# A change to a kernel

A Trainium2 kernel in raw Bass. Each change is traced through the code before it is run; then its result is given, and at the end why.

## The inputs

From the reference program:

~~~python
kernel_name = 'mk_vit_tower_cls_d4_tok_img1024_r4_e944b1'
~~~

The reference program's inputs, by name, type and shape:

~~~text
x: float32 [8, 256, 256, 1]
cls_tok: float32 [1, 1, 256]
L0_tok_Wa: float32 [1024, 1]
L0_tok_ba: float32 [1]
L0_tok_Wd1: float32 [3072, 3]
L0_tok_bd1: float32 [3]
L0_tok_Wd2: float32 [12288, 3]
L0_tok_bd2: float32 [3]
L0_tok_Wd3: float32 [49152, 3]
L0_tok_bd3: float32 [3]
L0_attn_Wk: float32 [64, 256]
L0_attn_Wv: float32 [64, 256]
L0_attn_Wq: float32 [64, 256]
L0_attn_Wg: float32 [1, 256]
L0_attn_bg: float32 [1]
L0_attn_Wo: float32 [256, 64]
L0_ffn_norm_scale: float32 [256]
L0_ffn_w_router: float32 [8, 256]
L0_ffn_w_up: float32 [8, 1024, 256]
L0_ffn_w_down: float32 [8, 256, 512]
L1_attn_Wq_down: float32 [256, 1024]
L1_attn_Wk_down: float32 [256, 1024]
L1_attn_Wv_down: float32 [256, 1024]
L1_attn_Wq_up_c: float32 [64, 8]
L1_attn_Wq_up_e: float32 [64, 8]
L1_attn_Wk_up_c: float32 [64, 8]
L1_attn_Wk_up_e: float32 [64, 8]
L1_attn_Wv_up: float32 [64, 16]
L1_attn_Wc: float32 [256, 256]
L1_ffn_w_router: float32 [16, 256]
L1_ffn_gate_up_proj: float32 [16, 256, 1024]
L1_ffn_down_proj: float32 [16, 512, 256]
L1_ffn_w_gate: float32 [512, 256]
L1_ffn_w_up: float32 [512, 256]
L1_ffn_w_down: float32 [256, 512]
L2_attn_Win_f: float32 [1024, 256]
L2_attn_convw_f: float32 [512, 4]
L2_attn_convb_f: float32 [512]
L2_attn_Wx_f: float32 [80, 512]
L2_attn_Wdt_f: float32 [512, 16]
L2_attn_bdt_f: float32 [512]
L2_attn_Alog_f: float32 [512, 32]
L2_attn_Dp_f: float32 [512]
L2_attn_Wout_f: float32 [256, 512]
L2_attn_ln_g_f: float32 [256]
L2_attn_ln_b_f: float32 [256]
L2_attn_Win_b: float32 [1024, 256]
L2_attn_convw_b: float32 [512, 4]
L2_attn_convb_b: float32 [512]
L2_attn_Wx_b: float32 [80, 512]
L2_attn_Wdt_b: float32 [512, 16]
L2_attn_bdt_b: float32 [512]
L2_attn_Alog_b: float32 [512, 32]
L2_attn_Dp_b: float32 [512]
L2_attn_Wout_b: float32 [256, 512]
L2_attn_ln_g_b: float32 [256]
L2_attn_ln_b_b: float32 [256]
L2_attn_Wfuse: float32 [256, 512]
L2_attn_bfuse: float32 [256]
L2_ffn_gate_w: float32 [8, 256]
L2_ffn_down_w: float32 [8, 64, 256]
L2_ffn_down_b: float32 [8, 64]
L2_ffn_up_w: float32 [8, 256, 64]
L2_ffn_up_b: float32 [8, 256]
L3_attn_W_Q: float32 [256, 256]
L3_attn_W_K: float32 [256, 256]
L3_attn_W_V: float32 [256, 256]
L3_attn_W_K_prime: float32 [256, 256]
L3_attn_W_O: float32 [256, 256]
L3_attn_alpha: float32 []
L3_ffn_router_w: float32 [32, 256]
L3_ffn_router_b: float32 [32]
L3_ffn_weights1: float32 [32, 256, 64]
L3_ffn_bias1: float32 [32, 64]
L3_ffn_weights2: float32 [32, 64, 256]
L3_ffn_bias2: float32 [32, 256]
~~~

## The kernel

This version passes the check below. Parts that the changes do not touch are left out, as marked.

~~~python
from contextlib import ExitStack
import numpy as np
import concourse.bass as bass
from concourse import mybir
F32 = mybir.dt.float32
BF16 = mybir.dt.bfloat16
U32 = mybir.dt.uint32
ALU = mybir.AluOpType
ACT = mybir.ActivationFunctionType
AX = mybir.AxisListType.X
P = 128
B = 8
D = 256
C = D // P
IMG = 256
T = IMG + 1
TP = 3 * P
BANK = 512
NEG = -1.0e30
# ... lines 20 to 24 left out
def signal(nc, ctx, name):
    return ctx.enter_context(nc.semaphore(name))
class Link:
    def __init__(self, eng, sem):
        self.eng, self.sem, self.i, self.per, self.k, self.done = eng, sem, None, 0, 0, 0
    def __call__(self, ins):
        ins.then_inc(self.sem, 1)
        self.k += 1
        at = self.done + self.k
        self.eng.wait_ge(self.sem, at if self.i is None else self.i * self.per + at)
    def enter(self, i, per):
        self.done, self.k, self.i, self.per = self.done + self.k, 0, i, per
    def leave(self, rounds):
        assert self.k == self.per, (self.k, self.per)
        self.done, self.k, self.i = self.done + rounds * self.per, 0, None
def settle(eng, k):
    eng.sem_inc(k.passed, 1)
# ... lines 42 to 69 left out
def section_tokens(nc, k, img, wa, wd, tok_b):
    rows = [IMG >> l for l in range(4)]
    cols = [8 >> l for l in range(4)]
    BB = 2
    G = 32
    with ExitStack() as ctx:
        sb = lambda name, shape: ctx.enter_context(nc.sbuf_tensor("tok_" + name, shape, F32))
# ... lines 77 to 85 left out
        bias = sb("bias", [P, 10])
        part = sb("part", [P, 20])
        lg = sb("lg", [P, 20])
        ex = sb("ex", [P, 20])
        mx = sb("mx", [P, 6])
# ... lines 91 to 97 left out
        with nc.Block() as block:
# ... lines 99 to 122 left out
            def _(dve):
# ... lines 124 to 132 left out
                src = pix
                for l in (1, 2, 3):
# ... lines 135 to 148 left out
                    src = low[l]
                dve.wait_ge(w_in, 16 * 17)
# ... lines 151 to 173 left out
                nc.vector.tensor_tensor(lg3, lg3, mx[:].unsqueeze(2).broadcast_to([P, 6, 3]), ALU.subtract).then_inc(logits, 1)
# ... lines 175 to 188 left out
                for l in (3, 2, 1):
                    R, N = cols[l], rows[l]
                    for bb in range(BB):
                        L0, L1 = lo[:, bb, 0:R, 0:2 * N:2], lo[:, bb, 0:R, 1:2 * N:2]
                        H0, H1 = hi[:, bb, 0:R, 0:2 * N:2], hi[:, bb, 0:R, 1:2 * N:2]
                        nc.vector.tensor_tensor(L0, low[l][:, bb], det[l][:, bb, 0], ALU.add)
                        nc.vector.tensor_tensor(L1, low[l][:, bb], det[l][:, bb, 0], ALU.subtract)
                        nc.vector.tensor_tensor(H0, det[l][:, bb, 1], det[l][:, bb, 2], ALU.add)
                        last = nc.vector.tensor_tensor(H1, det[l][:, bb, 1], det[l][:, bb, 2], ALU.subtract)
                    link(last)
                    dst = low[l - 1] if l > 1 else pix
                    for bb in range(BB):
                        L, Hh = lo[:, bb, 0:R, 0:2 * N], hi[:, bb, 0:R, 0:2 * N]
                        nc.vector.tensor_tensor(dst[:, bb, 0::2, :], L, Hh, ALU.add)
                        last = nc.vector.tensor_tensor(dst[:, bb, 1::2, :], L, Hh, ALU.subtract)
                        if l == 1:
                            last.then_inc(rec_done, 1)
                    if l > 1:
                        link(last)
                        link(nc.vector.tensor_scalar_mul(dst[:], dst[:], 0.5))
# ... lines 209 to 215 stand in the diff
            for c in range(C):
                ins = nc.tensor.matmul(ps[:, 0, 0:T], k.mean[:], k.h[:, c, i:i + 1, :], start=(c == 0), stop=(c == C - 1))
            ins.then_inc(k.ln_mean, 1)
        def variance(i):
            pe.wait_ge(k.ln_sqd, i + 1)
            if i:
                pe.wait_ge(k.ln_log, i)
            for c in range(C):
                ins = nc.tensor.matmul(ps[:, 1, 0:T], k.mean[:], sq[i % 2][:, c, :], start=(c == 0), stop=(c == C - 1))
            ins.then_inc(k.ln_var, 1)
        mean(0)
        for i in range(B):
# ... lines 228 to 233 stand in the diff
            act.wait_ge(k.ln_cent, i + 1)
            if i >= 2:
                act.wait_ge(k.ln_var, i - 1)
            nc.scalar.activation(sq[i % 2][:], k.x[:, :, i, :], ACT.Square).then_inc(k.ln_sqd, 1)
        def root(i):
            act.wait_ge(k.ln_var, i + 1)
            if i:
                act.wait_ge(k.ln_free, i + 1)
            nc.scalar.activation(rstd[:], ps[:, 1, 0:T], ACT.Ln, bias=k.eps[:, 0:1]).then_inc(k.ln_log, 1)
            act.wait_ge(k.ln_log, i + 1)
            nc.scalar.activation(rstd[:], rstd[:], ACT.Exp, scale=-0.5).then_inc(k.ln_std, 1)
        square(0)
        for i in range(B):
# ... lines 247 to 253 stand in the diff
        def normalize(i):
            dve.wait_ge(k.ln_std, i + 1)
            nc.vector.tensor_tensor(k.x[:, :, i, :], k.x[:, :, i, :], rstd[:].unsqueeze(1).broadcast_to([P, C, T]), ALU.mult).then_inc(k.ln_free, 1)
        dve.sem_inc(k.ln_free, 1)
        center(0)
        for i in range(B):
# ... lines 260 to 391 stand in the diff
RING, NB, NE = 3, 6, 4
def attention_slots(A, fold):
    n = {}
    def use(*key):
        n[key] = len(n)
    if fold:
        for m in range(3):
            for c in range(C):
                use("fold", m, c)
    for u in range(-2, U + 2):
        i, g = u // G, u % G
        for a in range(A):
            for jp in range(2):
                if 0 <= u + 1 < U:
                    use("s1", u + 1, a, jp)
# ... lines 407 to 431 left out
def section_attention(nc, k, tag, causal, scale, con, w_q, w_k, w_v, w_o, fold=None, rope=None, w_k2=None, alpha=None):
    A = 2 if w_k2 is not None else 1
    QS = 2 if rope else 1
    MR = 24 if rope else 16
    SW = 384 if causal else 512
    with ExitStack() as ctx:
        sb = lambda name, shape, dt=F32: ctx.enter_context(nc.sbuf_tensor(tag + "_" + name, shape, dt))
        ps = lambda name, shape: ctx.enter_context(nc.psum_tensor(tag + "_" + name, shape, F32))
        wq, wk = sb("wq", [P, QS, C, G * P]), sb("wk", [P, A, C, G * P])
        wv, wo = sb("wv", [P, C, D]), sb("wo", [P, G, D])
# ... lines 442 to 448 left out
        ex = sb("ex", [P, NE, 2, SW])
        pl = sb("pl", [HEADS, 2, A, 256])
# ... lines 451 to 467 left out
        ln_tensor, ln_scalar, ln_vector = layer_norm(nc, k, None)
# ... lines 469 to 569 left out
                def project(u):
                    i, g = u // G, u % G
                    cols = slice(g * P, g * P + P)
                    dst = take("q", u)
                    for r in range(QS):
                        for c in range(C):
                            ins = nc.tensor.matmul(dst[:, r, 0:T], wq[:, r, c, cols], k.x[:, c, i, :], start=(c == 0), stop=(c == C - 1))
                    given(ins)
                    dst = take("k", u)
                    for a in range(A):
                        for c in range(C):
                            ins = nc.tensor.matmul(dst[:, a, 0:T], wk[:, a, c, cols], k.x[:, c, i, :], start=(c == 0), stop=(c == C - 1))
                    given(ins)
                    if g == 0:
                        dst = take("v", i)
                        for t in range(2):
                            for c in range(C):
                                nc.tensor.matmul(dst[:, 0, t * D:t * D + D], k.x[:, c, i, t * P:t * P + P], wv[:, c, :], start=(c == 0), stop=(c == C - 1))
                        pe.wait_ge(s["xl_in"], i + 1)
                        for c in range(C):
                            ins = nc.tensor.matmul(dst[0:HEADS, 1, 0:D], xl[:, i % 2, c, :], wv[:, c, :], start=(c == 0), stop=(c == C - 1))
                        given(ins)
# ... lines 592 to 700 left out
                def outward(i):
                    dst = take("w", i)
                    read_out(pe, "le", i)
                    pe.wait_ge(s["og_in"], (i + 1) * G)
                    for c in range(C):
                        for g in range(G):
                            ins = nc.tensor.matmul(dst[:, c, 0:T], wo[:, g, c * P:c * P + P], og[:, i % 2, g, :], start=(g == 0), stop=(g == G - 1))
                    given(ins)
# ... lines 709 to 758 left out
                def weigh(u, a, jp):
                    ua = u * A + a
                    done(act, "s2", u, a, jp)
                    if ua >= 2:
                        act.wait_ge(s["av_done"], ua - 1)
                    released(nc.scalar.activation(ex[:, (ua * 2 + 1 - jp) % NE], bank("s2", u, a, jp)[:, :, 0:SW], ACT.Exp, scale=scale), "s2", u, a, jp)
# ... lines 765 to 920 left out
                def add(i):
                    done(dve, "w", i)
                    released(nc.vector.tensor_tensor(k.h[:, :, i, :], k.h[:, :, i, :], bank("w", i)[:, :, 0:T], ALU.add), "w", i)
# ... lines 924 to 949 left out
DI, NS_, RK, KC = 512, 32, 16, 4
DJ = DI // P
NQ_ = 8
QN = NS_ // NQ_
TU = T + KC - 1
def section_mamba(nc, k, con, dirs, bfuse):
    with ExitStack() as ctx:
        sb = lambda name, shape, dt=F32: ctx.enter_context(nc.sbuf_tensor("ssm_" + name, shape, dt))
        ps = lambda name, shape: ctx.enter_context(nc.psum_tensor("ssm_" + name, shape, F32))
        w_in, w_x = sb("win", [P, C, 2 * DI]), sb("wx", [P, DJ, 2 * NS_ + RK])
        w_dt = sb("wdt", [2 * NS_ + RK, DI])
        w_out, w_fu = sb("wout", [P, DJ, D]), sb("wfu", [P, C, D])
        cols = sb("cols", [P, DJ, KC + 3])
# ... lines 963 to 967 left out
        part = sb("part", [2 * NS_, 2, T], BF16)
# ... lines 969 to 976 left out
        py = ps("py", [P, 2, BANK])
# ... lines 978 to 982 left out
        ln_tensor, ln_scalar, ln_vector = layer_norm(nc, k, None)
# ... lines 984 to 993 left out
            def link(ins):
                n[0] += 1
                assert n[0] <= per
                ins.then_inc(sem, 1)
                eng.wait_ge(sem, i * per + n[0])
            return link
        for d, w in enumerate(dirs):
            n_w = 9 + (d == 0)
            with nc.Block() as block:
# ... lines 1003 to 1018 left out
                        nc.gpsimd.tensor_copy(dst, k.x[:, :, bass.ds(i, 1), :].rearrange("p c o t -> p c (o t)")).then_inc(s["x_in"], 1)
# ... lines 1020 to 1075 left out
                    def project(i, n):
                        pe.wait_ge(s["proj_free"], Turn(i, 8, 2)(n - 1))
                        for c in range(C):
                            ins = nc.tensor.matmul(pm[:, n % 2, 0:T], w_in[:, c, n * P:n * P + P], k.xb[:, c, 0:T], start=(c == 0), stop=(c == C - 1))
                        ins.then_inc(s["proj_done"], 1)
# ... lines 1081 to 1112 left out
                    def outward(i, v, m):
                        if m == 0:
                            pe.wait_ge(s["ys_done"], Turn(i, DJ, 2)(DJ))
                        c = m // 2
                        for j in (2 * (m % 2), 2 * (m % 2) + 1):
                            ins = nc.tensor.matmul(pm[:, c, 0:T], w_out[:, j, c * P:c * P + P], zs2[:, v, j, :], start=(j == 0), stop=(j == DJ - 1))
                        if m == 3:
                            ins.then_inc(s["o_done"], 1)
# ... lines 1121 to 1190 left out
                def _(act):
# ... lines 1192 to 1256 left out
                    def body(i, v, before, after):
                        for n in range(NCH):
# ... lines 1259 to 1263 left out
                            for m in range(NQ_):
                                st = q * NQ_ + m
# ... lines 1266 to 1289 left out
                def _(dve):
# ... lines 1291 to 1300 left out
                    dve.sem_inc(s["y_free"], 2)
                    dve.sem_inc(s["ys_done"], 2)
                    def split(i, m):
                        r = slice(0, 2 * NS_)
                        dve.wait_ge(s["split_a"], 2 * i + m + 1)
                        nc.vector.tensor_tensor(pm[r, 0, 0:T], pm[r, 0, 0:T], part[:, m, :], ALU.subtract).then_inc(s["split_d"], 1)
                    def out_chunk(i, v, j):
                        dve.wait_ge(s["y_free"], Turn(i, NCH, 2)((j + 1) * QN))
                        nc.vector.scalar_tensor_tensor(out=py[:, j % 2, 0:T], in0=uc2[:, v, j, :], scalar=cols[:, j, KC + 2:KC + 3], in1=py[:, j % 2, 0:T], op0=ALU.mult, op1=ALU.add).then_inc(s["main_link"], 1)
                        dve.wait_ge(s["main_link"], Turn(i, DJ)(j + 1))
                        nc.vector.tensor_tensor(zs2[:, v, j, :], zs2[:, v, j, :], py[:, j % 2, 0:T], ALU.mult).then_inc(s["ys_done"], 1)
                    def tail(i, step):
                        if step == 0:
                            dve.wait_ge(s["t_done"], i + 1)
                            nc.vector.tensor_tensor(k.ln_cen[:], k.ln_sq[:], pm[:, 0, 0:T].unsqueeze(1).broadcast_to([P, C, T]), ALU.subtract).then_inc(s["cent"], 1)
                        if step == 1:
                            dve.wait_ge(s["std"], i + 1)
                            nc.vector.tensor_tensor(k.ln_cen[:], k.ln_cen[:], pm[:, 1, 0:T].unsqueeze(1).broadcast_to([P, C, T]), ALU.mult).then_inc(s["scaled"], 1)
                        if step == 2:
                            dve.wait_ge(s["f_done"], i + 1)
                            for c in range(C):
                                hb = k.h[:, c, bass.ds(i, 1), :].rearrange("p o t -> p (o t)")
# ... lines 1323 to 1327 left out
                    def body(i, v, before, after):
                        for n in range(NCH):
# ... lines 1330 to 1333 left out
                            for m in range(4):
                                b2 = pb[:, 2 * (m % 2):2 * (m % 2) + 2, 0:T]
                                dve.wait_ge(s["b_done"], Turn(i, SUB)(4 * n + m + 1))
                                nc.vector.tensor_tensor(b2, b2, dtu2[:, v, j:j + 1, :].broadcast_to([P, 2, T]), ALU.mult).then_inc(s["b_set"], 1)
# ... lines 1338 to 1351 left out
                    split(0, 0)
                    split(0, 1)
# ... lines 1354 to 1358 left out
def section_adapters(nc, k, w_g, w_d, b_d, w_u, b_u):
    E, BN = 8, 64
    HC = E * BN // P
    with ExitStack() as ctx:
        sb = lambda name, shape, dt=F32: ctx.enter_context(nc.sbuf_tensor("ada_" + name, shape, dt))
        ps = lambda name, shape: ctx.enter_context(nc.psum_tensor("ada_" + name, shape, F32))
        wg, wd, wu = sb("wg", [P, C, E]), sb("wd", [P, C, E * BN]), sb("wu", [P, HC, D])
# ... lines 1366 to 1384 stand in the diff
            def _(sp):
                for dst, src in ((wg[:], w_g), (wd[:], w_d), (wu[:], w_u), (bd[:], b_d), (bu[:], b_u), (iota[:], k.iota[0:E].partition_broadcast(P))):
# ... lines 1387 to 1486 stand in the diff
def chunk_width(m):
    return min(P, NTOK - m * P)
def section_sparse(nc, k, tag, E, top, w_router, w_up, w_down, b_router=None, scale=None, shared=False):
    K = 2 if top == "softmax2" else 1
    rms = top == "softmax2"
    glu = top != "one"
    NBLK = (K * NTOK + E * (P - 1)) // P
    HID = 512
    J = HID // P
    WR, XR, YR, GR = (3, 4, 3, 4) if glu else (6, 6, 4, 4)
    EH = E // 2 if E > 16 else E
    with ExitStack() as ctx:
        sb = lambda name, shape, dt=F32: ctx.enter_context(nc.sbuf_tensor(tag + "_" + name, shape, dt))
        ps = lambda name, shape: ctx.enter_context(nc.psum_tensor(tag + "_" + name, shape, F32))
        w_r, rb, sc = sb("wr", [P, C, E]), sb("rb", [P, E]), sb("sc", [P, C])
        iota = sb("iota", [P, 48])
# ... lines 1503 to 1507 left out
        lg, wk = sb("lg", [P, NCK, E]), sb("wk", [P, NCK, E])
        hot = sb("hot", [P, K, NCK, E])
        hotb = sb("hotb", [P, E, NCK], BF16)
        mx, st, gt = sb("mx", [P, 2, NCK]), sb("st", [P, NCK]), sb("gt", [P, 3, NCK])
# ... lines 1512 to 1519 left out
        if glu:
            up, down = sb("up", [P, WR, C, 2 * HID]), sb("down", [P, WR, J, D])
            act_g, hid, ht = sb("actg", [P, HID]), sb("hid", [P, 2, HID]), sb("ht", [P, J, P])
        else:
            wt, ht = sb("wt", [P, WR, 2 * 64 + D + 1]), sb("ht", [64 + 1, 2, P])
# ... lines 1525 to 1529 left out
        pl = k.ln_ps
# ... lines 1531 to 1536 left out
        wsem = [signal(nc, ctx, tag + "_w_in%d" % v) for v in range(WR)]
        xsem = [signal(nc, ctx, tag + "_x_in%d" % v) for v in range(XR)]
        ysem = [signal(nc, ctx, tag + "_y_out%d" % v) for v in range(YR)]
        scattered = signal(nc, k.ctx, tag + "_scattered")
        gsem = [signal(nc, k.ctx, tag + "_g_in%d" % v) for v in range(GR)]
        ln_tensor, ln_scalar, ln_vector = layer_norm(nc, k, None)
# ... lines 1543 to 1946 left out
        sb = lambda name, shape, dt=F32: ctx.enter_context(nc.sbuf_tensor(name, shape, dt))
# ... lines 1948 to 1956 left out
        k.xb = sb("xb", [P, C, TP])
        k.cls = sb("cls", [P, C])
        k.ones = sb("ones", [P, TP])
        k.mean = sb("mean", [P, P])
        k.ident = sb("ident", [P, P])
        k.eps = sb("eps", [P, 2])
        k.junk = sb("junk", [P, P])
        k.ln_cen, k.ln_sq, k.ln_rstd = sb("ln_cen", [P, C, T]), sb("ln_sq", [P, C, T]), sb("ln_rstd", [P, T])
        k.ln_ps = ctx.enter_context(nc.psum_tensor("ln_ps", [P, 2, BANK], F32))
        k.iota, k.tri, k.ctx = a["iota"], a["tri"], ctx
# ... lines 1967 to 1993 left out
def kmajor(w):
    K, M = w.shape
    return np.ascontiguousarray(w.reshape(K // P, P, M).transpose(1, 0, 2))
def kmajors(w):
    E, K, M = w.shape
    return np.ascontiguousarray(w.reshape(E, K // P, P, M).transpose(0, 2, 1, 3))
def pad_rows(w):
    M = w.shape[1]
    q = w.reshape(G, J4, DH, M)
    return np.concatenate([q, np.zeros_like(q)], axis=2).reshape(G, P, M).transpose(1, 0, 2)
def pad_cols(w):
    K = w.shape[0]
# ... lines 2006 to 2022 left out
    mask = np.triu(np.full((P, P), NEG, np.float32), 1)
# ... lines 2024 to 2053 left out
    down = lambda w: w.T.reshape(HEADS, 64, D).transpose(1, 0, 2)
    for n in "qkv":
        a["lat_%sd" % n] = down(i["L1_attn_W%s_down" % n])
    turned = np.arange(8) ^ 1
# ... lines 2058 to 2107 left out
~~~

## The check

Each version is built for the chip and then run in the instruction-level simulator with its race detector on. The run must end, and the outputs must be finite and agree with the reference within bounds. A version can fail by a data race, a semaphore race, a deadlock, NaN or inf, wrong values, a read of memory that it has not written, or a refusal by the build. The simulator fills memory that was never written with NaN and refuses most reads of bytes that still belong to an earlier tile.

## Change 1, to the kernel above

~~~diff
--- before.py
+++ after.py
@@ -209,7 +209,7 @@
         clear(nc, k, sigs)
 def layer_norm(nc, k, block, after=None):
     sq, rstd, ps = [k.ln_sq, k.ln_cen], k.ln_rstd, k.ln_ps
-    def tensor(pe):
+    def tensor(pe, use=None):
         def mean(i):
             if i:
                 pe.wait_ge(k.ln_cent, i)
@@ -228,6 +228,11 @@
             if i + 1 < B:
                 mean(i + 1)
             variance(i)
+            if use and i >= 2:
+                use(i - 2)
+        if use:
+            use(B - 2)
+            use(B - 1)
     def scalar(act):
         act.preload_act_table_set("natural_log_exp_and_others")
         def square(i):
@@ -247,7 +252,7 @@
             if i + 1 < B:
                 square(i + 1)
             root(i)
-    def vector(dve):
+    def vector(dve, use=None):
         def center(i):
             dve.wait_ge(k.ln_mean, i + 1)
             nc.vector.tensor_tensor(k.x[:, :, i, :], k.h[:, :, i, :], ps[:, 0, 0:T].unsqueeze(1).broadcast_to([P, C, T]), ALU.subtract).then_inc(k.ln_cent, 1)
@@ -260,132 +265,197 @@
             if i + 1 < B:
                 center(i + 1)
             normalize(i)
+            if use:
+                dve.wait_ge(k.ln_free, i + 2)
+                use(i)
     return tensor, scalar, vector
 def section_memory(nc, k, wqv, wk, wg, bg, wo):
     M = 64
     SC = 1.0 / (M ** 0.5) / (T ** 0.5)
+    T1 = T - P
+    S3 = T + T1
     with ExitStack() as ctx:
         sb = lambda name, shape: ctx.enter_context(nc.sbuf_tensor("mem_" + name, shape, F32))
         ps = lambda name, shape: ctx.enter_context(nc.psum_tensor("mem_" + name, shape, F32))
         w_qv, w_k = sb("wqv", [P, C, 2 * M]), sb("wk", [P, C, M])
-        w_g, w_gb = sb("wg", [P, C]), sb("wgb", [P, C, P])
+        w_g, w_gd = sb("wg", [P, C]), sb("wgd", [P, C, B * B])
         w_o, nbg = sb("wo", [M, D]), sb("nbg", [P, 1])
-        mask = sb("mask", [P, T])
-        q_t, v_t = sb("q", [M, T]), sb("v", [M, T])
-        keys = sb("keys", [P, 3, M])
-        gate, cum, ccol = sb("gate", [P, T]), sb("cum", [P, T]), sb("ccol", [P, 2])
-        dec = sb("dec", [P, 2, T])
-        wei = sb("wei", [P, 3, T])
+        pick = sb("pick", [B, B, P])
+        q_t, v_t = sb("q", [M, 2, T]), sb("v", [M, 2, T])
+        keys = sb("keys", [P, 2, 3, M])
+        gate, cum, ccol = sb("gate", [B, T]), sb("cum", [B, T]), sb("ccol", [P, 2, B])
+        dec, wei = sb("dec", [P, 2, S3]), sb("wei", [P, 2, S3 + 1])
         reads = sb("reads", [M, T])
-        p_v, p_qo, p_g, p_s = ps("pv", [P, BANK]), ps("pqo", [P, 2, BANK]), ps("pg", [P, BANK]), ps("ps", [P, BANK])
-        p_r = ps("pr", [P, BANK])
-        p_k = k.ln_ps[:, 0, :]
-        p_s1 = k.ln_ps[:, 1, :]
-        names = "w_in w_ready mask_set x_in proj qv_out keys_out gate_pre exp_gate gate_one log_gate cols decays scored weighed readed reads_out outed".split()
+        p_qv, p_k, p_c = ps("pqv", [P, 2, BANK]), ps("pk", [P, BANK]), ps("pc", [P, BANK])
+        p_s, p_r = ps("ps", [P, BANK]), ps("pr", [P, BANK])
+        p_o, p_z = k.ln_ps, p_r
+        names = ("w_in w_ready z_done exp_gate gate_one log_gate cum_set turned ccol_set qv_done qv_out keys_done keys_out spread cols decays masked "
+                 "scored weighed readed reads_out out_done outed").split()
         s = {n: signal(nc, ctx, "mem_" + n) for n in names}
         ln_tensor, ln_scalar, ln_vector = layer_norm(nc, k, None)
         with nc.Block() as block:
             @block.sync
             def _(sp):
-                for dst, src in ((w_qv[:], wqv), (w_k[:], wk), (w_g[:], wg), (w_o[:], wo), (nbg[:], bg.partition_broadcast(P))):
+                for dst, src in ((w_g[:], wg), (nbg[:], bg.partition_broadcast(P)), (w_qv[:], wqv), (w_k[:], wk), (w_o[:], wo)):
                     sp.dma_start(dst, src).then_inc(s["w_in"], 16)
             @block.gpsimd
             def _(pool):
-                nc.gpsimd.memset(mask[:], SC).then_inc(s["mask_set"], 1)
-                pool.wait_ge(s["mask_set"], 1)
-                nc.gpsimd.affine_select(out=mask[:], in_=mask[:], compare_op=ALU.is_ge, fill=0.0, base=0,
-                                        pattern=[[1, T]], channel_multiplier=-1).then_inc(s["mask_set"], 1)
-                with pool.Fori(0, B) as i:
-                    pool.wait_ge(k.ln_free, i + 2)
-                    pool.wait_ge(s["keys_out"], i + 1)
-                    nc.gpsimd.tensor_copy(k.xb[:, :, 0:T], k.x[:, :, bass.ds(i, 1), :].rearrange("p c o t -> p c (o t)")).then_inc(s["x_in"], 1)
+                for i in range(B):
+                    pool.wait_ge(s["decays"], i + 1)
+                    for t in range(2):
+                        part = dec[:, i % 2, t * T:t * T + P]
+                        ins = nc.gpsimd.affine_select(out=part, in_=part, compare_op=ALU.is_ge, fill=0.0, base=0,
+                                                      pattern=[[1, P]], channel_multiplier=-1)
+                    ins.then_inc(s["masked"], 1)
             @block.tensor
             def _(pe):
-                ln_tensor(pe)
-                pe.wait_ge(s["w_ready"], 1)
-                pe.wait_ge(k.ln_free, B + 1)
+                def gate_row(i):
+                    if i == 0:
+                        pe.wait_ge(s["w_ready"], 1)
+                    pe.wait_ge(k.ln_free, i + 2)
+                    for c in range(C):
+                        ins = nc.tensor.matmul(p_z[0:B, 0:T], w_gd[:, c, i * B:i * B + B], k.x[:, c, i, :], start=(i + c == 0), stop=(i == B - 1 and c == C - 1))
+                    if i == B - 1:
+                        ins.then_inc(s["z_done"], 1)
+                def project(i):
+                    if i >= 2:
+                        pe.wait_ge(s["qv_out"], i - 1)
+                    for c in range(C):
+                        ins = nc.tensor.matmul(p_qv[:, i % 2, 0:T], w_qv[:, c, :], k.x[:, c, i, :], start=(c == 0), stop=(c == C - 1))
+                    ins.then_inc(s["qv_done"], 1)
+                    if i:
+                        pe.wait_ge(s["keys_out"], i)
+                    for t in range(3):
+                        w = min(P, T - t * P)
+                        for c in range(C):
+                            ins = nc.tensor.matmul(p_k[0:w, t * M:t * M + M], k.x[:, c, i, t * P:t * P + w], w_k[:, c, :], start=(c == 0), stop=(c == C - 1))
+                    ins.then_inc(s["keys_done"], 1)
+                def spread(i):
+                    if i == 0:
+                        pe.wait_ge(s["cum_set"], 1)
+                        pe.wait_ge(s["keys_out"], 1)
+                        for t in range(2):
+                            ins = nc.tensor.transpose(p_k[:, 3 * M + t * B:3 * M + t * B + B], cum[:, t * P:t * P + P], k.ident[0:B, 0:B])
+                        ins.then_inc(s["turned"], 1)
+                    else:
+                        pe.wait_ge(s["cols"], i)
+                    nc.tensor.matmul(p_c[:, 0:T], pick[:, i, :], cum[:], start=True, stop=True).then_inc(s["spread"], 1)
+                def score(i):
+                    pe.wait_ge(s["qv_out"], i + 1)
+                    if i:
+                        pe.wait_ge(s["weighed"], i)
+                    q, v = q_t[:, i % 2, :], v_t[:, i % 2, :]
+                    nc.tensor.matmul(p_s[:, 0:T], v[:, 0:P], q, start=True, stop=True)
+                    nc.tensor.matmul(p_s[:, T:S3], v[:, P:2 * P], q[:, P:T], start=True, stop=True)
+                    nc.tensor.matmul(p_s[0:1, S3:S3 + 1], v[:, 2 * P:T], q[:, 2 * P:T], start=True, stop=True).then_inc(s["scored"], 1)
+                def read(i):
+                    pe.wait_ge(s["weighed"], i + 1)
+                    pe.wait_ge(s["keys_out"], i + 1)
+                    if i:
+                        pe.wait_ge(s["reads_out"], i)
+                    nc.tensor.matmul(p_r[0:M, 0:T], keys[:, i % 2, 0, :], wei[:, i % 2, 0:T], start=True, stop=False)
+                    nc.tensor.matmul(p_r[0:M, P:T], keys[:, i % 2, 1, :], wei[:, i % 2, T:S3], start=False, stop=False)
+                    nc.tensor.matmul(p_r[0:M, 2 * P:T], keys[0:1, i % 2, 2, :], wei[0:1, i % 2, S3:S3 + 1], start=False, stop=True).then_inc(s["readed"], 1)
+                def outward(i):
+                    pe.wait_ge(s["reads_out"], i + 1)
+                    if i:
+                        pe.wait_ge(s["outed"], i)
+                    else:
+                        pe.wait_ge(k.ln_free, B + 1)
+                    for c in range(C):
+                        ins = nc.tensor.matmul(p_o[:, c, 0:T], w_o[:, c * P:c * P + P], reads[:], start=True, stop=True)
+                    ins.then_inc(s["out_done"], 1)
+                ln_tensor(pe, gate_row)
                 pe.wait_ge(s["w_in"], 16 * 5)
-                with pe.Fori(0, B) as i:
-                    pe.wait_ge(s["x_in"], i + 1)
-                    pe.wait_ge(s["outed"], i + 1)
-                    for c in range(C):
-                        nc.tensor.matmul(p_g[:, 0:T], w_gb[:, c, :], k.xb[:, c, 0:T], start=(c == 0), stop=(c == C - 1))
-                    for c in range(C):
-                        nc.tensor.matmul(p_qo[0:M, 0, 0:T], w_qv[:, c, 0:M], k.xb[:, c, 0:T], start=(c == 0), stop=(c == C - 1))
-                    for c in range(C):
-                        nc.tensor.matmul(p_v[0:M, 0:T], w_qv[:, c, M:2 * M], k.xb[:, c, 0:T], start=(c == 0), stop=(c == C - 1))
-                    for t in range(3):
-                        for c in range(C):
-                            ins = nc.tensor.matmul(p_k[:, t * M:t * M + M], k.xb[:, c, t * P:t * P + P], w_k[:, c, :], start=(c == 0), stop=(c == C - 1))
-                    ins.then_inc(s["proj"], 1)
-                    pe.wait_ge(s["qv_out"], i + 1)
-                    nc.tensor.matmul(p_s[:, 0:T], v_t[:, 0:P], q_t[:], start=True, stop=True)
-                    nc.tensor.matmul(p_s1[:, 0:T - P], v_t[:, P:2 * P], q_t[:, P:T], start=True, stop=True)
-                    nc.tensor.matmul(p_s1[0:1, 256:257], v_t[:, 2 * P:T], q_t[:, 2 * P:T], start=True, stop=True).then_inc(s["scored"], 1)
-                    pe.wait_ge(s["weighed"], i + 1)
-                    pe.wait_ge(s["keys_out"], i + 2)
-                    nc.tensor.matmul(p_r[0:M, 0:T], keys[:, 0, :], wei[:, 0, :], start=True, stop=False)
-                    nc.tensor.matmul(p_r[0:M, 0:T], keys[:, 1, :], wei[:, 1, :], start=False, stop=False)
-                    nc.tensor.matmul(p_r[0:M, 0:T], keys[0:1, 2, :], wei[0:1, 2, :], start=False, stop=True).then_inc(s["readed"], 1)
-                    pe.wait_ge(s["reads_out"], i + 1)
-                    for c in range(C):
-                        ins = nc.tensor.matmul(p_qo[:, c, 0:T], w_o[:, c * P:c * P + P], reads[:], start=True, stop=True)
-                    ins.then_inc(k.ffn_out, 1)
+                project(0)
+                pe.wait_ge(s["exp_gate"], 1)
+                spread(0)
+                for i in range(B):
+                    score(i)
+                    if i:
+                        outward(i - 1)
+                    if i + 1 < B:
+                        project(i + 1)
+                        spread(i + 1)
+                    read(i)
+                outward(B - 1)
             @block.scalar
             def _(act):
+                def take_qv(i):
+                    act.wait_ge(s["qv_done"], i + 1)
+                    if i >= 2:
+                        act.wait_ge(s["scored"], i - 1)
+                    nc.scalar.copy(q_t[:, i % 2, :], p_qv[0:M, i % 2, 0:T])
+                    nc.scalar.copy(v_t[:, i % 2, :], p_qv[M:2 * M, i % 2, 0:T]).then_inc(s["qv_out"], 1)
+                def take_keys(i):
+                    act.wait_ge(s["keys_done"], i + 1)
+                    if i >= 2:
+                        act.wait_ge(s["readed"], i - 1)
+                    nc.scalar.copy(keys[:, i % 2, 0:2, :], p_k[:, 0:2 * M].rearrange("p (t m) -> p t m", t=2))
+                    nc.scalar.copy(keys[0:1, i % 2, 2, :], p_k[0:1, 2 * M:3 * M]).then_inc(s["keys_out"], 1)
+                def decay(i):
+                    act.wait_ge(s["cols"], i + 1)
+                    nc.scalar.activation(dec[:, i % 2, :], dec[:, i % 2, :], ACT.Exp).then_inc(s["decays"], 1)
+                def take_reads(i):
+                    act.wait_ge(s["readed"], i + 1)
+                    if i:
+                        act.wait_ge(s["out_done"], i)
+                    nc.scalar.mul(reads[:], p_r[0:M, 0:T], SC).then_inc(s["reads_out"], 1)
                 ln_scalar(act)
-                act.preload_act_table_set("natural_log_exp_and_others")
-                link = Link(act, k.act_link)
-                with act.Fori(0, B) as i:
-                    act.wait_ge(s["proj"], i + 1)
-                    nc.scalar.activation(gate[:], p_g[:, 0:T], ACT.Exp, bias=nbg[:], scale=-1.0).then_inc(s["exp_gate"], 1)
-                    nc.scalar.copy(q_t[:], p_qo[0:M, 0, 0:T])
-                    nc.scalar.copy(v_t[:], p_v[0:M, 0:T]).then_inc(s["qv_out"], 1)
-                    act.wait_ge(s["gate_one"], i + 1)
-                    nc.scalar.activation(gate[:], gate[:], ACT.Ln).then_inc(s["log_gate"], 1)
-                    act.wait_ge(s["cols"], i + 1)
-                    nc.scalar.activation(dec[:, 0, :], dec[:, 0, :], ACT.Exp)
-                    nc.scalar.activation(dec[:, 1, P:T], dec[:, 1, P:T], ACT.Exp).then_inc(s["decays"], 1)
-                    act.wait_ge(s["readed"], i + 1)
-                    nc.scalar.copy(reads[:], p_r[0:M, 0:T]).then_inc(s["reads_out"], 1)
+                act.wait_ge(s["w_ready"], 1)
+                act.wait_ge(s["z_done"], 1)
+                nc.scalar.activation(gate[:], p_z[0:B, 0:T], ACT.Exp, bias=nbg[0:B, :], scale=-1.0).then_inc(s["exp_gate"], 1)
+                take_qv(0)
+                take_keys(0)
+                act.wait_ge(s["gate_one"], 1)
+                nc.scalar.activation(gate[:], gate[:], ACT.Ln).then_inc(s["log_gate"], 1)
+                decay(0)
+                for i in range(B):
+                    if i + 1 < B:
+                        take_qv(i + 1)
+                        take_keys(i + 1)
+                        decay(i + 1)
+                    take_reads(i)
             @block.vector
             def _(dve):
                 link = Link(dve, k.dve_link)
+                def columns(i):
+                    dve.wait_ge(s["spread"], i + 1)
+                    nc.vector.tensor_scalar(dec[:, i % 2, 0:T], p_c[:, 0:T], ccol[:, 0, i:i + 1], 0.0, ALU.subtract, ALU.min)
+                    nc.vector.tensor_scalar(dec[:, i % 2, T:S3], p_c[:, P:T], ccol[:, 1, i:i + 1], 0.0, ALU.subtract, ALU.min).then_inc(s["cols"], 1)
+                def weigh(i):
+                    dve.wait_ge(s["scored"], i + 1)
+                    dve.wait_ge(s["masked"], i + 1)
+                    if i >= 2:
+                        dve.wait_ge(s["readed"], i - 1)
+                    nc.vector.tensor_copy(wei[0:1, i % 2, S3:S3 + 1], p_s[0:1, S3:S3 + 1])
+                    nc.vector.tensor_tensor(wei[:, i % 2, 0:S3], p_s[:, 0:S3], dec[:, i % 2, :], ALU.mult).then_inc(s["weighed"], 1)
+                def add(i):
+                    dve.wait_ge(s["out_done"], i + 1)
+                    hb = k.h[:, :, i, :]
+                    nc.vector.tensor_tensor(hb, hb, p_o[:, :, 0:T], ALU.add).then_inc(s["outed"], 1)
+                link(nc.vector.memset(w_gd[:], 0.0))
+                link(nc.vector.tensor_copy(pick[:], k.ident[0:B, 0:B].unsqueeze(2).broadcast_to([B, B, P])))
                 dve.wait_ge(s["w_in"], 16 * 5)
-                link(nc.vector.tensor_scalar_mul(nbg[:], nbg[:], -1.0))
-                nc.vector.memset(wei[:], 0.0)
-                link(nc.vector.tensor_copy(w_gb[:], w_g[:].unsqueeze(2).broadcast_to([P, C, P])))
-                nc.vector.memset(keys[:], 0.0).then_inc(s["w_ready"], 1)
-                dve.sem_inc(s["keys_out"], 1)
-                dve.sem_inc(s["outed"], 1)
+                nc.vector.tensor_copy(w_gd[:, :, 0:B * B:B + 1], w_g[:].unsqueeze(2).broadcast_to([P, C, B]))
+                nc.vector.tensor_scalar_mul(nbg[:], nbg[:], -1.0).then_inc(s["w_ready"], 1)
                 ln_vector(dve)
-                dve.wait_ge(s["mask_set"], 2)
-                with dve.Fori(0, B) as i:
-                    link.enter(i, 7)
-                    dve.wait_ge(s["proj"], i + 1)
-                    nc.vector.tensor_copy(keys[:], p_k[:, 0:3 * M].rearrange("p (t m) -> p t m", t=3)).then_inc(s["keys_out"], 1)
-                    dve.wait_ge(s["exp_gate"], i + 1)
-                    link(nc.vector.tensor_scalar_add(gate[:], gate[:], 1.0))
-                    link(nc.vector.reciprocal(gate[:], gate[:]))
-                    nc.vector.tensor_scalar_add(gate[:], gate[:], 1e-8).then_inc(s["gate_one"], 1)
-                    dve.wait_ge(s["log_gate"], i + 1)
-                    link(nc.vector.tensor_tensor_scan(cum[:], k.ones[:, 0:T], gate[:], 0.0, ALU.mult, ALU.add))
-                    for t in range(2):
-                        link(nc.vector.tensor_tensor_reduce(k.junk[:, 0:P], cum[:, t * P:t * P + P], k.ident[:], 1.0, 0.0,
-                                                            ALU.mult, ALU.add, ccol[:, t:t + 1]))
-                    nc.vector.tensor_scalar(dec[:, 0, 0:T], cum[:, 0:T], ccol[:, 0:1], 0.0, ALU.subtract, ALU.min)
-                    nc.vector.tensor_scalar(dec[:, 1, P:T], cum[:, P:T], ccol[:, 1:2], 0.0, ALU.subtract, ALU.min).then_inc(s["cols"], 1)
-                    dve.wait_ge(s["scored"], i + 1)
-                    nc.vector.tensor_tensor(wei[:, 0, :], p_s[:, 0:T], mask[:], ALU.mult)
-                    nc.vector.tensor_tensor(wei[0:1, 2, 256:257], p_s1[0:1, 256:257], mask[0:1, 0:1], ALU.mult)
-                    link(nc.vector.tensor_tensor(wei[:, 1, P:T], p_s1[:, 0:T - P], mask[:, 0:T - P], ALU.mult))
-                    dve.wait_ge(s["decays"], i + 1)
-                    link(nc.vector.tensor_tensor(wei[:, 0, :], wei[:, 0, :], dec[:, 0, :], ALU.mult))
-                    nc.vector.tensor_tensor(wei[:, 1, P:T], wei[:, 1, P:T], dec[:, 1, P:T], ALU.mult).then_inc(s["weighed"], 1)
-                    dve.wait_ge(k.ffn_out, i + 1)
-                    hb = k.h[:, :, bass.ds(i, 1), :].rearrange("p c o t -> p c (o t)")
-                    nc.vector.tensor_tensor(hb, hb, p_qo[:, :, 0:T], ALU.add).then_inc(s["outed"], 1)
-                link.leave(B)
+                dve.wait_ge(s["exp_gate"], 1)
+                link(nc.vector.tensor_scalar_add(gate[:], gate[:], 1.0))
+                link(nc.vector.reciprocal(gate[:], gate[:]))
+                nc.vector.tensor_scalar_add(gate[:], gate[:], 1e-8).then_inc(s["gate_one"], 1)
+                dve.wait_ge(s["log_gate"], 1)
+                nc.vector.tensor_tensor_scan(cum[:], k.ones[0:B, 0:T], gate[:], 0.0, ALU.mult, ALU.add).then_inc(s["cum_set"], 1)
+                dve.wait_ge(s["turned"], 1)
+                link(nc.vector.tensor_copy(ccol[:], p_k[:, 3 * M:3 * M + 2 * B].rearrange("p (t b) -> p t b", t=2)))
+                columns(0)
+                for i in range(B):
+                    weigh(i)
+                    if i:
+                        add(i - 1)
+                    if i + 1 < B:
+                        columns(i + 1)
+                add(B - 1)
         clear(nc, k, s.values())
 HEADS, DH, G, J4 = 16, 16, 4, 4
 U = B * G
@@ -1366,19 +1436,18 @@
         bd, bu = sb("bd", [P, HC]), sb("bu", [P, C, E])
         iota = sb("iota", [P, E])
         pool_ = sb("pool", [P, C, B])
-        pb_ = sb("poolb", [P, C, P])
-        gw = sb("gw", [P, B, E])
-        lg, ex = sb("lg", [P, E]), sb("ex", [P, E])
-        st = sb("st", [P, 4])
-        mx, ix, fx = sb("mx", [P, 8]), sb("ix", [P, 8], U32), sb("fx", [P, 2])
-        hot = sb("hot", [P, 2, E])
-        bias = sb("bias", [P, C, B])
+        lg, ex, wt = sb("lg", [B, E]), sb("ex", [B, E]), sb("wt", [B, E])
+        st = sb("st", [B, 4])
+        mx, ix, fx = sb("mx", [B, 8]), sb("ix", [B, 8], U32), sb("fx", [B, 2])
+        hot = sb("hot", [B, 2, E])
+        diag = sb("diag", [B, B, E])
+        gcol = sb("gcol", [P, B, HC])
+        bias, bprod = sb("bias", [P, C, B]), sb("bprod", [P, C, B, E])
         hid = sb("hid", [P, 2, HC, T])
-        junk = sb("junk", [P, E])
-        gcol = sb("gcol", [P, B, HC])
         pl = ps("pl", [P, BANK])
         ph = ps("ph", [P, 2, 2, BANK])
-        s = {n: signal(nc, ctx, "ada_" + n) for n in "w_in pooled logits sm_in sm_out ready h_done h_act h_scaled y_done y_free".split()}
+        py = k.ln_ps
+        s = {n: signal(nc, ctx, "ada_" + n) for n in "w_in pooled logits sm_in sm_out diag_set spread gates_set h_done h_act h_scaled y_done y_out".split()}
         ln_tensor, ln_scalar, ln_vector = layer_norm(nc, k, None)
         with nc.Block() as block:
             @block.sync
@@ -1387,100 +1456,106 @@
                     sp.dma_start(dst, src).then_inc(s["w_in"], 16)
             @block.tensor
             def _(pe):
+                def down(i, half):
+                    if i:
+                        pe.wait_ge(s["h_act"], 2 * i + half - 1)
+                    for o in range(2):
+                        j = 2 * half + o
+                        for c in range(C):
+                            ins = nc.tensor.matmul(ph[:, half, o, 0:T], wd[:, c, j * P:j * P + P], k.x[:, c, i, :], start=(c == 0), stop=(c == C - 1))
+                    ins.then_inc(s["h_done"], 1)
+                def up(i):
+                    pe.wait_ge(s["h_scaled"], i + 1)
+                    if i:
+                        pe.wait_ge(s["y_out"], i)
+                    for c in range(C):
+                        for j in range(HC):
+                            ins = nc.tensor.matmul(py[:, c, 0:T], wu[:, j, c * P:c * P + P], hid[:, i % 2, j, :], start=(j == 0), stop=(j == HC - 1))
+                    ins.then_inc(s["y_done"], 1)
                 ln_tensor(pe)
                 pe.wait_ge(s["w_in"], 16 * 6)
-                with pe.Fori(0, B) as i:
-                    pe.wait_ge(s["pooled"], i + 1)
-                    for c in range(C):
-                        ins = nc.tensor.matmul(pl[:, 0:E], pb_[:, c, :], wg[:, c, :], start=(c == 0), stop=(c == C - 1))
-                    ins.then_inc(s["logits"], 1)
-                pe.wait_ge(s["ready"], 1)
-                pe.wait_ge(s["y_free"], 1)
-                with pe.Fori(0, B) as i:
-                    xb = [k.x[:, c, bass.ds(i, 1), :] for c in range(C)]
-                    for half in range(2):
-                        pe.wait_ge(s["h_act"], 2 * i + half + 1)
-                        for o in range(2):
-                            j = 2 * half + o
-                            for c in range(C):
-                                ins = nc.tensor.matmul(ph[:, half, o, 0:T], wd[:, c, j * P:j * P + P], xb[c], start=(c == 0), stop=(c == C - 1))
-                        ins.then_inc(s["h_done"], 1)
-                    pe.wait_ge(s["h_scaled"], i + 1)
-                    pe.wait_ge(s["y_free"], i + 1)
-                    for c in range(C):
-                        for j in range(HC):
-                            ins = nc.tensor.matmul(k.ln_ps[:, c, 0:T], wu[:, j, c * P:c * P + P], hid[:, 0, j, :], start=(j == 0), stop=(j == HC - 1))
-                    ins.then_inc(s["y_done"], 1)
+                pe.wait_ge(s["pooled"], 1)
+                for c in range(C):
+                    ins = nc.tensor.matmul(pl[0:B, 0:E], pool_[:, c, :], wg[:, c, :], start=(c == 0), stop=(c == C - 1))
+                ins.then_inc(s["logits"], 1)
+                for half in range(2):
+                    down(0, half)
+                pe.wait_ge(s["diag_set"], 1)
+                nc.tensor.matmul(pl[:, 0:B * E], k.ones[0:B, 0:P], diag[:].rearrange("p b e -> p (b e)"), start=True, stop=True).then_inc(s["spread"], 1)
+                for i in range(B):
+                    if i + 1 < B:
+                        for half in range(2):
+                            down(i + 1, half)
+                    up(i)
             @block.scalar
             def _(act):
                 ln_scalar(act)
-                with act.Fori(0, B) as i:
-                    act.wait_ge(s["sm_in"], i + 1)
-                    nc.scalar.activation(ex[:], lg[:], ACT.Exp).then_inc(s["sm_out"], 1)
+                act.wait_ge(s["sm_in"], 1)
+                nc.scalar.activation(ex[:], lg[:], ACT.Exp).then_inc(s["sm_out"], 1)
                 act.wait_ge(s["w_in"], 16 * 6)
-                act.sem_inc(s["h_act"], 2)
-                with act.Fori(0, B) as i:
-                    act.wait_ge(s["y_free"], i + 1)
+                for i in range(B):
                     for j in range(HC):
-                        act.wait_ge(s["h_done"], 2 * i + j // 2 + 1)
-                        ins = nc.scalar.activation(hid[:, 0, j, :], ph[:, j // 2, j % 2, 0:T], ACT.Gelu, bias=bd[:, j:j + 1])
+                        if j % 2 == 0:
+                            act.wait_ge(s["h_done"], 2 * i + j // 2 + 1)
+                        if i >= 2 and j == 0:
+                            act.wait_ge(s["y_done"], i - 1)
+                        ins = nc.scalar.activation(hid[:, i % 2, j, :], ph[:, j // 2, j % 2, 0:T], ACT.Gelu, bias=bd[:, j:j + 1])
                         if j % 2:
                             ins.then_inc(s["h_act"], 1)
             @block.vector
             def _(dve):
-                ln_vector(dve)
-                dve.wait_ge(k.ln_free, B + 1)
                 link = Link(dve, k.dve_link)
+                def pool_image(i):
+                    ins = nc.vector.tensor_reduce(pool_[:, :, i], k.x[:, :, i, :], AX, ALU.add)
+                    if i == B - 1:
+                        link(ins)
+                def scale(i):
+                    dve.wait_ge(s["h_act"], 2 * i + 2)
+                    g = gcol[:, i, :].unsqueeze(2).broadcast_to([P, HC, T])
+                    nc.vector.tensor_tensor(hid[:, i % 2], hid[:, i % 2], g, ALU.mult).then_inc(s["h_scaled"], 1)
+                def add(i):
+                    dve.wait_ge(s["y_done"], i + 1)
+                    for c in range(C):
+                        hb = k.h[:, c, i, :]
+                        ins = nc.vector.scalar_tensor_tensor(out=hb, in0=py[:, c, 0:T], scalar=bias[:, c, i:i + 1], in1=hb, op0=ALU.add, op1=ALU.add)
+                    ins.then_inc(s["y_out"], 1)
+                ln_vector(dve, pool_image)
+                nc.vector.tensor_scalar_mul(pool_[:], pool_[:], 1.0 / T).then_inc(s["pooled"], 1)
+                dve.wait_ge(s["logits"], 1)
+                link(nc.vector.tensor_reduce(st[:, 0:1], pl[0:B, 0:E], AX, ALU.max))
+                nc.vector.tensor_scalar(lg[:], pl[0:B, 0:E], st[:, 0:1], None, ALU.subtract).then_inc(s["sm_in"], 1)
                 dve.wait_ge(s["w_in"], 16 * 6)
+                dve.wait_ge(s["sm_out"], 1)
+                link(nc.vector.tensor_reduce(st[:, 1:2], ex[:], AX, ALU.add))
+                link(nc.vector.reciprocal(st[:, 1:2], st[:, 1:2]))
+                link(nc.vector.tensor_scalar(ex[:], ex[:], st[:, 1:2], None, ALU.mult))
+                link(nc.vector.max(mx[:], ex[:]))
+                link(nc.vector.max_index(ix[:], mx[:], ex[:]))
+                link(nc.vector.tensor_tensor(st[:, 2:3], mx[:, 0:1], mx[:, 1:2], ALU.add))
+                link(nc.vector.tensor_scalar_add(st[:, 2:3], st[:, 2:3], 1e-8))
+                nc.vector.reciprocal(st[:, 2:3], st[:, 2:3])
+                link(nc.vector.tensor_copy(fx[:], ix[:, 0:2]))
+                for j in range(2):
+                    ins = nc.vector.tensor_scalar(hot[:, j], iota[0:B, :], fx[:, j:j + 1], mx[:, j:j + 1], ALU.is_equal, ALU.mult)
+                link(ins)
+                link(nc.vector.tensor_tensor(wt[:], hot[:, 0], hot[:, 1], ALU.add))
+                link(nc.vector.tensor_scalar(wt[:], wt[:], st[:, 2:3], None, ALU.mult))
+                nc.vector.tensor_tensor(diag[:], wt[:].unsqueeze(1).broadcast_to([B, B, E]), k.ident[0:B, 0:B].unsqueeze(2).broadcast_to([B, B, E]), ALU.mult).then_inc(s["diag_set"], 1)
+                dve.wait_ge(s["spread"], 1)
+                for half in range(2):
+                    r = slice(64 * half, 64 * half + 64)
+                    src = pl[r, 0:B * E].rearrange("p (b j e) -> p b j e", b=B, e=2)
+                    nc.vector.tensor_copy(gcol[r], src[:, :, :, half])
+                gates = pl[:, 0:B * E].rearrange("p (b e) -> p b e", b=B)
                 for c in range(C):
-                    ins = nc.vector.tensor_reduce(pool_[:, c, :], k.x[:, c], AX, ALU.add)
+                    ins = nc.vector.tensor_tensor(bprod[:, c], gates, bu[:, c, :].unsqueeze(1).broadcast_to([P, B, E]), ALU.mult)
                 link(ins)
-                link(nc.vector.tensor_scalar_mul(pool_[:], pool_[:], 1.0 / T))
-                with dve.Fori(0, B) as i:
-                    link.enter(i, 19)
-                    link(nc.vector.tensor_copy(pb_[:], pool_[:, :, bass.ds(i, 1)].broadcast_to([P, C, P])))
-                    dve.sem_inc(s["pooled"], 1)
-                    dve.wait_ge(s["logits"], i + 1)
-                    link(nc.vector.tensor_reduce(st[:, 0:1], pl[:, 0:E], AX, ALU.max))
-                    nc.vector.tensor_scalar(lg[:], pl[:, 0:E], st[:, 0:1], None, ALU.subtract).then_inc(s["sm_in"], 1)
-                    dve.wait_ge(s["sm_out"], i + 1)
-                    link(nc.vector.tensor_reduce(st[:, 1:2], ex[:], AX, ALU.add))
-                    link(nc.vector.reciprocal(st[:, 1:2], st[:, 1:2]))
-                    link(nc.vector.tensor_scalar(ex[:], ex[:], st[:, 1:2], None, ALU.mult))
-                    settle(dve, k)
-                    link(nc.vector.max(mx[:], ex[:]))
-                    settle(dve, k)
-                    link(nc.vector.max_index(ix[:], mx[:], ex[:]))
-                    link(nc.vector.tensor_tensor(st[:, 2:3], mx[:, 0:1], mx[:, 1:2], ALU.add))
-                    link(nc.vector.tensor_scalar_add(st[:, 2:3], st[:, 2:3], 1e-8))
-                    link(nc.vector.reciprocal(st[:, 2:3], st[:, 2:3]))
-                    link(nc.vector.tensor_copy(fx[:], ix[:, 0:2]))
-                    for j in range(2):
-                        link(nc.vector.tensor_scalar(hot[:, j], iota[:], fx[:, j:j + 1], mx[:, j:j + 1], ALU.is_equal, ALU.mult))
-                    link(nc.vector.tensor_tensor(hot[:, 0], hot[:, 0], hot[:, 1], ALU.add))
-                    g = gw[:, bass.ds(i, 1), :].rearrange("p o e -> p (o e)")
-                    link(nc.vector.tensor_scalar(hot[:, 1], hot[:, 0], st[:, 2:3], None, ALU.mult))
-                    link(nc.vector.tensor_copy(g, hot[:, 1]))
-                    for c in range(C):
-                        link(nc.vector.tensor_tensor_reduce(junk[:], bu[:, c, :], hot[:, 1], 1.0, 0.0, ALU.mult, ALU.add, st[:, 2 + c:3 + c]))
-                    link(nc.vector.tensor_copy(bias[:, :, bass.ds(i, 1)].rearrange("p c o -> p (c o)"), st[:, 2:4]))
-                link.leave(B)
-                for half in range(2):
-                    src = gw[64 * half:64 * half + 64].rearrange("p b (j e) -> p b j e", e=2)
-                    link(nc.vector.tensor_copy(gcol[64 * half:64 * half + 64], src[:, :, :, half]))
-                dve.sem_inc(s["y_free"], 1)
-                dve.sem_inc(s["ready"], 1)
-                with dve.Fori(0, B) as i:
-                    link.enter(i, 1)
-                    dve.wait_ge(s["h_act"], 2 * i + 4)
-                    g = gcol[:, bass.ds(i, 1), :].rearrange("p o j -> p j o").broadcast_to([P, HC, T])
-                    nc.vector.tensor_tensor(hid[:, 0], hid[:, 0], g, ALU.mult).then_inc(s["h_scaled"], 1)
-                    dve.wait_ge(s["y_done"], i + 1)
-                    hb = k.h[:, :, bass.ds(i, 1), :].rearrange("p c o t -> p c (o t)")
-                    link(nc.vector.tensor_tensor(hb, hb, k.ln_ps[:, :, 0:T], ALU.add))
-                    bb = bias[:, :, bass.ds(i, 1)].broadcast_to([P, C, T])
-                    nc.vector.tensor_tensor(hb, hb, bb, ALU.add).then_inc(s["y_free"], 1)
-                link.leave(B)
+                link(nc.vector.tensor_reduce(bias[:], bprod[:], AX, ALU.add))
+                for i in range(B):
+                    scale(i)
+                    if i:
+                        add(i - 1)
+                add(B - 1)
         clear(nc, k, s.values())
 NTOK = B * T
 NCK = -(-NTOK // P)
~~~

### Trace

1. Hunks in order.
- `layer_norm.tensor` gains `use`, called with `i - 2` after `variance(i)`, then with B-2 and B-1.
- `layer_norm.vector` gains `use(i)` behind `ln_free >= i + 2`.
- `section_memory`: unrolled pipeline; new SBUF `w_gd`, `pick`, two-slot `q_t`, `v_t`, `keys`, `dec`, `wei`; PSUM `p_qv` (2 banks), `p_k`, `p_c`, `p_s`, `p_r` (also `p_z`), `p_o = k.ln_ps`; new semaphores.
- `section_adapters` buffers: 8-partition router tiles, `diag`, `bprod`, `py = k.ln_ps`.
- `section_adapters` engines: batched router in `pl`, two-slot `hid`, `down`/`up`/`scale`/`add`.

2. Space. Memory: 2+1+1+1+1 plus `ln_ps` 2 = 8 banks, as before. `S3` = 257+129 = 386, and column 386 lies inside one 512 bank. `p_k` uses columns 0..207. Adapters: 1+4+2 = 7 banks.

3. Does the hook deadlock the norm? `gate_row(i-2)` waits `ln_free >= i`, which is `normalize(i-2)`. That needs `root(i-2)`, hence `variance(i-2)`, already issued, and on VectorE `center(i-1)`, whose `mean(i-1)` is issued too. `gate_row(0)` needs `w_ready`, raised before `ln_vector`. No cycle forms.

4. `w_gd`: the memset is linked, then the diagonal copy follows; `w_ready` sits on the later `tensor_scalar_mul(nbg...)`. The Trainium skill's PSUM page gives VectorE and ScalarE strict FIFO queues, so the increment on the last instruction covers the group. The `p_z` group starts at `i + c == 0` and no other matmul touches `p_r` until `read(0)`. TensorE waits `exp_gate >= 1` before `spread(0)`, so the Exp has left that bank.

5. Bank `p_k`, first trip. Accesses: `project(0)` writes 0..191; `take_keys(0)` reads on ScalarE after `keys_done >= 1`; the transposes write 192..207 after `keys_out >= 1`; VectorE copies `ccol` after `turned >= 1`, linked. Can `project(1)` collide with that copy? TensorE runs `score(0)` then `project(1)`, waiting only `qv_out >= 1` and `keys_out >= 1`. `score(0)` has `if i:` on `weighed`; `outward` is skipped at i = 0. `project(1)`'s first wait needs `i >= 2`. The wait on `cols >= 1` comes in `spread(1)`, after `project(1)`.

6. So after `turned` reaches 1, TensorE issues the `p_c` matmul, three score matmuls, two `p_qv` matmuls, then six matmuls into `p_k[0:w, t*M:t*M+M]`. None of the waits passed (`cum_set`, `keys_out`, `qv_out`) follows the `ccol` copy. VectorE meanwhile reads `p_k[:, 192:208]` on all 128 partitions. The columns are disjoint from 0..191, but bank and quadrants are the same. The Trainium skill's PSUM page states that two engines on one bank and quadrant collide even at disjoint columns. Nothing orders the TensorE writes of `project(1)` with the VectorE read.

7. Does ScalarE join it? `take_keys(1)` waits `keys_done >= 2`, but it follows `decay(0)` in queue order, which waits `cols >= 1`, raised after the linked `ccol` copy. That pair is ordered; only the TensorE pair of step 6 stays open. The start flag of `project(1)` clears bits, not data, so `ccol` values survive if the accesses do not overlap in time.

8. `dec` slots. `columns(i)` waits only `spread >= i+1` and overwrites slot `i % 2`. Its previous users: `decay(i-2)`, the Pool select, `weigh(i-2)` on VectorE. `spread(i)` follows `read(i-2)` on TensorE, which waited `weighed >= i-1`. For i = 2: order is score(1), outward(0), project(2), spread(2), and `score(1)` waited `weighed >= 1`. For i = 7 `score(6)` waited `weighed >= 6`. Closed. `p_c`: `spread(i)` waits `cols >= i`.

9. `p_qv`, `q_t`, `v_t`. `project(i)` waits `qv_out >= i-1`, the copy of the same bank; `take_qv(i)` waits `scored >= i-1`. The copy `v_t <- p_qv[M:2*M]` moves partitions 64..127 to 0..63; both starts are quadrant starts, and whether the builder accepts the shift the Trainium skill does not say. This stays an open risk of refusal.

10. `keys`, `p_s`, `wei`, `p_r`, `reads`. For t = 2, w = 1 and only `p_k[0:1, 128:192]` is written and read. `score(i)` waits `weighed >= i`; `weigh(i)` reads `p_s[:, 0:386]`, fully written, and `[0:1, 386]`. `read(i)` waits `weighed`, `keys_out`, `reads_out >= i`; its later matmuls add onto columns whose bits the first set. `take_reads(i)` waits `out_done >= i`. `outward(0)` waits `ln_free >= 9`; later ones `outed >= i`.

11. Cycle test, trip i = 1. ScalarE: take_qv(2), take_keys(2) (`readed >= 1`), decay(2) (`cols >= 3`), take_reads(1). VectorE: weigh(1), add(0), columns(2). TensorE: score(1), outward(0) needs `reads_out >= 1`, from take_reads(0) after decay(1), which needs columns(1), after weigh(0) and spread(1); all come earlier. Last trip: read(7), take_reads(7), outward(7), add(7) resolve. No deadlock.

12. Values in memory. `pick[b, i, :]` = identity, so `p_c` holds `cum[i]` on all partitions; `ccol[p, t, i]` = `cum[i, t*128+p]`. The mask now covers only the 128 diagonal columns, where it can be zero; `SC` moves to `reads`. The Pool selects write disjoint ranges 0..127 and 257..384. Arithmetic matches.

13. Adapters, bank `pl`. Logits after `pooled`; VectorE reads after `logits`; the spread matmul waits `diag_set`, which follows `sm_out` and so `sm_in`. The unlinked `reciprocal(st[:, 2:3])` is followed by a linked copy and further links before its read. `gcol` copies precede two links before `scale(0)`. `mx[:, j]` and `fx` are both float32.

14. Adapters, main loop. `down(i, half)` waits `h_act >= 2i+half-1`: for i = 1, half 0 that is 1, the Gelu pair of `ph[:, 0]` at image 0; half 1 gives 2. `scale(i)` waits `2i+2`, right with the two seed increments gone. ScalarE waits `y_done >= i-1` before reusing `hid`. `up(0)` follows `h_scaled >= 1`, long after the norm left `ln_ps`. `down(0)` follows `pooled`, which follows all `normalize`. TensorE order down(1), up(0) has no cycle.

15. Weighing. One unordered pair stands in the printed lines: the VectorE read of `p_k[:, 192:208]` against the TensorE writes of `project(1)` into the same bank. The lack of order holds on every schedule; the bytes differ, so detection rests on the detector treating it as a bank conflict. The partition-shifted ScalarE copy is a lesser, build-time doubt. The forecast is a PSUM bank conflict on `p_k`.

Verdict before the run: it fails with a data race (chance of passing: 25 in 100).

### Result

The version failed with a data race.

~~~text
PsumBankConflict: PSUM bank conflict (core 0): DVE READ(mem_pk) and the earlier PE WRITE(mem_pk) both use PSUM bank 4, partitions 0-31, and nothing orders them: the earlier instruction is PE instruction #68 and engine DVE is only synchronized with PE instructions through #59.
Prior Instruction I-487 :  PE Matmult out=[dt.float32@mem_pk_set+64:[[512, 128], [1, 64]]] in=[dt.float32@mem_wk_set:[[128, 128], [1, 64]], dt.float32@x_set+385:[[4112, 128], [1, 128]]] start_tensor_calc=True stop_tensor_calc=False tile_size=(128, 128) tile_position=(0, 0) 
Current Instruction I-898 : DVE TensorCopy wait:S[mem_turned]>=1 out=[dt.float32@mem_ccol_set:[[16, 128], [1, 16]]] in=[dt.float32@mem_pk_set+192:[[512, 128], [1, 16]]]  update:S[dve_link]++1
~~~

## Trying a fix

Steps 5 and 6 found it: I-898 is VectorE's linked `ccol` copy at `mem_pk` offset 192, waiting `turned`; I-487, PE #68, is a `project(1)` key matmul at offset 64. VectorE is synchronized only through #59. The matmul must wait for the copy; `cols` supplies that.

~~~diff
--- before.py
+++ after.py
@@ -326,4 +326,5 @@
                     if i:
                         pe.wait_ge(s["keys_out"], i)
+                        pe.wait_ge(s["cols"], i)
                     for t in range(3):
                         w = min(P, T - t * P)
~~~

For `project(1)`, `cols >= 1` follows `columns(0)`, which comes after the linked `ccol` copy, so the key matmuls can no longer meet that read. `columns(i - 1)` needs only `spread(i - 1)`, already issued on TensorE, so no cycle forms, and `spread(i)` makes the same wait next. No space changes. The remaining risk is a later fault in either rewritten section that this conflict hid, such as the dropped `settle` calls. Chance of passing: 83 in 100.

The patched version passed the check.

The run confirms that ordering the key matmuls after `cols` cures the conflict and that it hid no second fault in the check; the patched version was not run on a chip. From image 2 on, the added wait gives no new order: `outward(i - 2)`, just before `project(i)` on TensorE, has already waited for `reads_out >= i - 1`, which `take_reads(i - 2)` raises behind `decay(i - 1)` and its wait `cols >= i` in ScalarE's queue. The forecast's "needs only `spread(i - 1)`" is false there: `weigh(i - 2)` precedes it in VectorE's queue.

## Why change 1 failed

The deciding rule is the one in the message and in step 6: two engines on one bank and quadrant must be ordered, even at disjoint columns. Before the change `ccol` was reduced from `cum` in SBUF, so VectorE's only read of `p_k` in the loop was the `keys` copy, and the next trip's key matmuls waited for `outed`, raised after it in VectorE's queue.

On a chip an overlap in time raises `PSUM_COLLISION`, and the colliding read can return wrong `ccol` values (not run).

The trace in hindsight. Steps 5 and 6 decided it: they listed TensorE's waits between the transposes and `project(1)` and found none behind the `ccol` copy.

The result settles the doubt of step 15: the detector reports a bank conflict at disjoint columns. The doubt of step 9 is settled too: the build accepted the copy from `p_qv[M:2 * M]`, and the patched version keeps it. The trace named no second fault, and the patched version's run showed none.

Step 4 inferred completion of the `w_gd` copy from FIFO queue order; the patched version keeps those lines, which shows only that the simulator accepts them. The bank count of step 2 assumed no further PSUM tensor in left-out lines.

To carry over. When a change parks a second result in the spare columns of a PSUM bank that a pipelined loop rewrites, list TensorE's waits up to its next write into that bank and check that every other engine's earlier read or write in the same quadrants of it is ordered before one of them, directly or through other engines. Disjoint columns in one bank and quadrant give no protection.
